# A change to a kernel

A Trainium2 kernel in raw Bass. Each change is traced through the code before it is run; then its result is given, and at the end why.

## The inputs

The reference program's inputs, by name, type and shape:

~~~text
x: float32 [8, 128, 256]
ctx_2048: float32 [8, 128, 256]
L0_attn_W_in: float32 [768, 256]
L0_attn_b_in: float32 [768]
L0_attn_W_out: float32 [256, 256]
L0_attn_b_out: float32 [256]
L0_xattn_W_fc: float32 [256, 256]
L0_xattn_b_fc: float32 [256]
L0_xattn_W_q: float32 [256, 256]
L0_xattn_b_q: float32 [256]
L0_xattn_W_k: float32 [256, 256]
L0_xattn_b_k: float32 [256]
L0_xattn_W_v: float32 [256, 256, 1, 1]
L0_xattn_b_v: float32 [256]
L0_ffn_gate_weight: float32 [64, 256]
L0_ffn_gate_up_weights: float32 [64, 256, 192]
L0_ffn_down_weights: float32 [64, 96, 256]
L1_attn_Wq: float32 [256, 256]
L1_attn_bq: float32 [256]
L1_attn_Wk: float32 [256, 256]
L1_attn_bk: float32 [256]
L1_attn_Wv: float32 [256, 256]
L1_attn_bv: float32 [256]
L1_attn_Wg: float32 [256, 256]
L1_attn_bg: float32 [256]
L1_attn_Wo: float32 [256, 256]
L1_attn_bo: float32 [256]
L1_xattn_Wq: float32 [512, 256]
L1_xattn_Wk: float32 [256, 64]
L1_xattn_Wv: float32 [256, 64]
L1_xattn_Wsk: float32 [256, 64]
L1_xattn_Wsv: float32 [256, 64]
L1_xattn_Wo: float32 [256, 256]
L1_ffn_router_weight: float32 [8, 256]
L1_ffn_gate_up_proj: float32 [8, 352, 256]
L1_ffn_down_proj: float32 [8, 256, 176]
L1_ffn_sh_gate_w: float32 [704, 256]
L1_ffn_sh_up_w: float32 [704, 256]
L1_ffn_sh_down_w: float32 [256, 704]
L1_ffn_shared_gate_w: float32 [1, 256]
~~~

## The kernel

This version passes the check below. Parts that the changes do not touch are left out, as marked.

~~~python
from contextlib import ExitStack
import numpy as np
import concourse.bass as bass
from concourse import mybir
F32 = mybir.dt.float32
F32R = mybir.dt.float32r
BF16 = mybir.dt.bfloat16
ALU = mybir.AluOpType
ACT = mybir.ActivationFunctionType
AX = mybir.AxisListType
P = 128
B = 8
T = B * P
D = 256
C = D // P
VW = 32
DH0, H0 = 16, 16
DH1, KV1, G1 = 8, 8, 4
HALF = 512
# ... lines 20 to 30 left out
def build(nc, a, out):
    ctx = ExitStack()
    with ctx:
        def sb(name, shape, dt=F32):
            return ctx.enter_context(nc.sbuf_tensor(name, shape, dt))
        sems = {}
        def S(name):
            if name not in sems:
                sems[name] = ctx.enter_context(nc.semaphore(name))
            return sems[name]
        loads = {}
        def const(layer, name, dt=F32):
            src = a[name]
# ... lines 44 to 48 left out
        def weight(layer, name):
            src = a[f"{layer}_{name}"]
# ... lines 51 to 59 left out
        W = {}
        XT = const("A", "x_t")
        hmask = const("A", "head_mask")
        causal = const("A2", "causal_bf16", BF16)
        ident16 = const("A2", "ident_bf16", BF16)
        ident = const("A2", "ident")
        X = const("A2", "x_rows")
        CTXT = const("B", "ctx_t")
# ... lines 68 to 75 left out
        assert filled["DE"] <= arena.shape[1]
        loads["D"].append((braw, a["D_brow"]))
# ... lines 78 to 89 stand in the diff
        vE = [sb(f"vE{u}", [P, 3 * KV1 * VW]) for u in range(3)]
        mcol = [sb(f"mcol{u}", [P, 32]) for u in range(2)]
# ... lines 92 to 95 left out
        pT = [sb(f"pT{u}", [P, 1024]) for u in range(2)]
        mx = [sb(f"mx{u}", [P, 8]) for u in range(2)]
        for u in range(2):
            loads["A"].append((v[u], a["A_ones_v"]))
        v3 = [x[:, :].rearrange("p (h w) -> p h w", w=VW)[:, :, 0:DH0] for x in v]
        oT = sb("oT", [P, 2, HALF])
# ... lines 102 to 108 stand in the diff
        agg = [sb(f"agg{u}", [P, 2]) for u in range(2)]
        newton8 = sb("newton8", [P, 5, 8])
        stats8 = sb("stats8", [P, B, 6])
        agg8 = sb("agg8", [P, B, 2])
# ... lines 113 to 119 stand in the diff
        rn = pT[0][:, 0:512]
        re = pT[0][:, 512:1024]
        f = [sb(f"f{u}", [P, 2 * D]) for u in range(2)]
        eg = [supT[u][:, :, :].rearrange("p c q -> p (c q)") for u in range(2)]
# ... lines 124 to 150 left out
        NW = 4
# ... lines 152 to 159 left out
        zero16 = sb("zero16", [P, HALF], BF16)
        ysb = e
        zsb = pT
# ... lines 163 to 169 stand in the diff
        Y = ps[:, 0:4, :]
        GU = [[ps[:, 4 + 2 * t + s, :] for s in range(2)] for t in range(2)]
        def tok(b):
            return bass.ds(b * P, P)
        def bc(ap, axis, n):
            x = ap.unsqueeze(axis)
# ... lines 176 to 188 stand in the diff
            return (L == "F") * per_block * BLOCKS["C"] + n
        EARLY = 5
        BEFORE = {"B": "A", "C": "B", "D": "C", "E": "D", "F": "E"}
        NEXT_IS_MOE = ("B", "E")
        def loaded(eng, layer):
            eng.wait_ge(S(f"{layer}_loaded"), 16 * len(loads[layer]))
        def settle(eng):
            eng.sem_inc(S("settled"), 1)
        def before_done(eng, L):
# ... lines 198 to 226 stand in the diff
            return n if 0 <= n < B else None
# ... lines 228 to 234 left out
        def moe_loads(sp, L):
# ... lines 236 to 238 left out
            def token_weights(x, k):
                runs = P // RUN[L]
                src = combine[L][bass.ds(x * runs, runs)]
                sp.dma_start(wbc[k][:, :], bc(src, 1, RUN[L])).then_inc(S(f"m_t{k}"), 16)
# ... lines 243 to 264 left out
            if L == "C":
                for M in ("D", "E"):
                    for t, src in loads[M]:
                        sp.dma_start(t[tuple(slice(None) for _ in t.shape)], src).then_inc(S(f"{M}_loaded"), 16)
            def refill(j, k):
                done = (j - 1) * (2 * NW) + 2 * k + 2
                sp.wait_ge(S("m_wl"), nm(L, 2, done))
                settle(sp)
                weights(j * NW + k, k)
                sp.wait_ge(S("m_a2"), nm(L, 2, done))
# ... lines 275 to 279 left out
            for k in range(BLOCKS[L] % NW):
# ... lines 281 to 296 stand in the diff
            load_weights("A")
            load_weights("A2")
            load_weights("B")
            moe_loads(sp, "C")
            def spread_queries(b):
                for t in range(2):
                    if b > 0:
                        sp.wait_ge(S("E_qma") if t else S("E_qm"), 4 * b if t else 2 * b)
                    for n, part, have in ((0, qh, "E_qh"), (2, qh, "E_qh"), (1, ql, "E_ql")):
                        sp.wait_ge(S(have), b + 1)
# ... lines 307 to 340 left out
            for h in range(2):
                sp.wait_ge(S("xn"), nb("F", 4 * h + 4))
# ... lines 343 to 345 left out
        def pe_T(pe, dst, w, src):
            for c in range(C):
                for k in range(C):
                    mm = pe.matmul(dst[:, c * P:(c + 1) * P], w[:, k, c * P:(c + 1) * P], src[:, k, :],
                                   start=(k == 0), stop=(k == C - 1))
            return mm
        def pe_rows(pe, dst, w, src):
# ... lines 353 to 482 stand in the diff
                if b > 0:
                    pe.wait_ge(S("D_rb"), 2 * b)
                    pe.wait_ge(S("D_ra"), b)
                    pe.wait_ge(S("D_v"), b)
                for n, w in enumerate(("wqk", "wgv")):
                    pe.matmul(ps[:, n, :], ones33[:, :], brow[:, n * HALF:(n + 1) * HALF], start=True, stop=False)
                    for k in range(C):
                        mm = pe.matmul(ps[:, n, :], XT[:, k, tok(b)], W["D", w][:, k, :], start=False, stop=(k == C - 1))
                    mm.then_inc(S("D_qkps" if n == 0 else "D_gvps"), 1)
            def sums(b):
# ... lines 493 to 502 left out
                for n, rows in enumerate((P // 2, P)):
                    for c in range(C):
                        for r in range(2):
                            k0, v0 = D + c * P + r * 64, c * D + r * P
                            mm = pe.matmul(ps[64 * r:64 * r + 64, 3, (n * C + c) * P:(n * C + c + 1) * P],
                                           f[u][0:rows, k0:k0 + 64], v[u][0:rows, v0:v0 + P], start=True, stop=True,
                                           tile_position=(0, 64 * r), skip_group_check=True)
# ... lines 510 to 543 left out
            def out_T(b):
                pe.wait_ge(S("E_an"), 2 * b + 2)
                for k in range(C):
                    mm = pe.transpose(MB[:, k * P:(k + 1) * P], an[:, k * P:(k + 1) * P], ident[:, :])
                mm.then_inc(S("E_atr"), 1)
            def out_project(b):
                pe.wait_ge(S("E_at"), b + 1)
                pe_rows(pe, MB[:, D:2 * D], W["E", "wo"], aT).then_inc(S("y"), 1)
            def x_T(b):
                pe.wait_ge(S("xn"), nb("E", b + 1))
                for k in range(C):
                    mm = pe.transpose(MB[:, k * P:(k + 1) * P], X[:, b, k * P:(k + 1) * P], ident[:, :])
                mm.then_inc(S("xtr"), 1)
# ... lines 557 to 677 left out
            def out_rows(b, r):
                pe.wait_ge(S("E_ot"), 2 * b + r + 1)
                if r == 0:
                    pe.wait_ge(S("xt"), nb("E", b + 1))
                else:
                    pe.wait_ge(S("E_an"), 2 * b + 1)
                for j in range(G1):
                    mm = pe.transpose(MB[:, j * P:(j + 1) * P], oT[:, r, (j % 2 * 2 + j // 2) * P:(j % 2 * 2 + j // 2 + 1) * P], ident[:, :])
                mm.then_inc(S("E_otr"), 1)
# ... lines 687 to 747 left out
        def pe_logits(pe, L, batches):
            w = 16 if L == "E" else E0
            for b in batches:
                pe.wait_ge(S("xt"), nb(L, b + 2))
                for c in range(C):
                    mm = pe.matmul(ps[:, 0, b * w:(b + 1) * w], XT[:, c, b * P:(b + 1) * P], W[L, "wr"][:, c, :],
                                   start=(c == 0), stop=(c == C - 1))
                mm.then_inc(S(f"{L}_lgps"), 1)
# ... lines 756 to 763 left out
        def pe_moe(pe, L):
# ... lines 765 to 806 left out
            for b in range(B):
                if b % 4 == 0:
                    pe.wait_ge(S("m_yt"), (L == "F") * 2 * C + b // 2 + 2)
# ... lines 810 to 813 left out
            if L == "C":
                for b in range(B):
                    pe.wait_ge(S("xn"), nb(L, b + 1))
                    for c in range(C):
                        mm = pe.transpose(ps[:, 2 * c + b // 4, (b % 4) * P:(b % 4 + 1) * P],
                                          X[:, b, c * P:(c + 1) * P], ident[:, :])
# ... lines 820 to 827 stand in the diff
            pe_moe(pe, "F")
        def act_x(act, L, b, bank):
# ... lines 830 to 889 stand in the diff
                act.wait_ge(S("D_gvps"), b + 1)
# ... lines 891 to 893 left out
                act.activation(eg[b % 2][:, :], ps[:, 1, 0:D], ACT.Exp, scale=-1.0).then_inc(S("D_eg"), 1)
                act.activation(v3[b % 2], ps[:, 1, D:2 * D].rearrange("p (h w) -> p h w", w=DH0), ACT.Copy)\
                   .then_inc(S("D_v"), 1)
            def exponentials(b):
# ... lines 898 to 900 left out
                act.activation(rn[:, :], rr[:, :], ACT.Relu, scale=-1.0).then_inc(S("D_rn"), 1)
                act.wait_ge(S("D_rn"), b + 1)
                act.activation(re[:, :], rn[:, :], ACT.Exp, scale=-1.0).then_inc(S("D_re"), 1)
# ... lines 904 to 924 left out
            def out_T(b):
                act.wait_ge(S("E_atr"), b + 1)
                act.activation(aT[:, :, :].rearrange("p c q -> p (c q)"), MB[:, 0:D], ACT.Copy)\
                   .then_inc(S("E_at"), 1)
# ... lines 929 to 959 left out
            def exps(b, k):
                n = b * STEPS + k
                act.wait_ge(S("E_sts"), n + 1)
                if n >= 8:
                    act.wait_ge(S("E_pv"), (n - 8) // 6 + 1)
                act.activation(PRING[n % 8], TRING[n % 3], ACT.Exp, scale=scale).then_inc(S("E_exp"), 1)
            def outputs(b, r):
                act.wait_ge(S("E_pv"), 2 * b + r + 1)
                if b > 0:
                    act.wait_ge(S("E_otr"), 2 * b - 1 + r)
                act.activation(oT[:, r, :].rearrange("p (x h q) -> p h x q", x=4, h=2),
                               OBK.rearrange("p (h x q) -> p h x q", x=4, h=2), ACT.Copy).then_inc(S("E_ot"), 1)
# ... lines 972 to 1043 left out
        def act_moe(act, L):
# ... lines 1045 to 1065 left out
            if L == "C":
                for h in range(2):
                    act.wait_ge(S("xtr"), nb(L, 4 * h + 4))
                    for c in range(C):
                        act.activation(XT[:, c, h * HALF:(h + 1) * HALF], ps[:, 2 * c + h, :], ACT.Copy)\
# ... lines 1071 to 1077 stand in the diff
            act_router(act, "E")
            act_moe(act, "F")
        def dve_stats(dve, L, b, u):
            dve.wait_ge(S("z"), nb(L, b + 2))
            dve.bn_stats(stats[:, :], z[u][:, :]).then_inc(S("stats"), 1)
# ... lines 1083 to 1157 stand in the diff
                rb3 = rb[:, :].rearrange("p (n two) -> p n two", two=2)
                dve.wait_ge(S("D_qkps"), b + 1)
                dve.tensor_tensor(ra[:, :], ps[:, 0, :], W["D", "cos"][:, :], ALU.mult).then_inc(S("D_ra"), 1)
                dve.tensor_tensor(rb3[:, :, 0], qk3[:, :, 1], W["D", "sin_lo"][:, :], ALU.mult).then_inc(S("D_rb"), 1)
                dve.tensor_tensor(rb3[:, :, 1], qk3[:, :, 0], W["D", "sin_hi"][:, :], ALU.mult).then_inc(S("D_rb"), 1)
# ... lines 1163 to 1166 left out
                dve.tensor_tensor(rr[:, :], ra[:, :], rb[:, :], ALU.add).then_inc(S("D_rr"), 1)
# ... lines 1168 to 1195 left out
            def residual(b):
                dve.wait_ge(S("y"), nb("E", b + 1))
                dve.tensor_tensor(z[b % 2][:, :], MB[:, D:2 * D], X[:, b, :], ALU.add).then_inc(S("z"), 1)
                dve_stats(dve, "E", b, b % 2)
            def normalized(L, b):
                u = b % 2
                dve.wait_ge(S("rstd"), nb(L, b + 1))
                dve.tensor_scalar(X[:, b, :], z[u][:, :], agg[u][:, 0:1], rstd[u][:, :], ALU.subtract, ALU.mult)\
                    .then_inc(S("xn"), 1)
# ... lines 1205 to 1359 left out
        def dve_moe(dve, L):
# ... lines 1361 to 1382 left out
            for h in range(2):
# ... lines 1384 to 1391 left out
                for b in range(4 * h, 4 * h + 4):
                    dve.wait_ge(S("stats"), nb(L, b + 1))
                    dve.bn_aggr(agg8[:, b, :], stats8[:, b, :]).then_inc(S("agg"), 1)
            for b in range(B):
                dve.wait_ge(S("agg"), nb(L, b + 1))
                dve.wait_ge(S("rstd"), nb(L, b // 4 * 4 + 4))
                dve.tensor_scalar(X[:, b, :], zsb[b // 4][:, (b % 4) * D:(b % 4 + 1) * D], agg8[:, b, 0:1],
                                  rstd8[:, b:b + 1], ALU.subtract, ALU.mult).then_inc(S("xn"), 1)
# ... lines 1400 to 1406 stand in the diff
            dve_router(dve, "E")
            dve_moe(dve, "F")
        def newton(pool, L, b, n, var, tmp, y):
            st = S("newton")
            v_, p_, t0, t1, t2 = (tmp[:, k] for k in range(5))
# ... lines 1412 to 1420 left out
            then(pool.tensor_scalar(t2, t1, -0.5, 1.5, ALU.mult, ALU.add), 5)
            pool.tensor_tensor(y, t2, p_, ALU.mult).then_inc(S("rstd"), n)
        def pool_rstd(pool, L, b, u):
# ... lines 1424 to 1468 stand in the diff
                    pool.dma_start(shared[u][96:KR, :], a["E_qrow"].bitcast(F32R)).then_inc(S("alibi_rows"), 16)
                    for t in range(2):
# ... lines 1471 to 1493 left out
        def pool_moe(pool, L):
# ... lines 1495 to 1524 left out
            for h in range(2):
# ... lines 1526 to 1539 stand in the diff
def constants():
    def bf16(x):
        return (np.ascontiguousarray(x, np.float32).view(np.uint32) >> 16).astype(np.uint16)
# ... lines 1543 to 1549 stand in the diff
        return np.where((delta >= 0) & (delta < width), np.float32(0), big)
    early, late, every = np.arange(64), 64 + np.arange(64), np.arange(P)
# ... lines 1552 to 1560 left out
    def ones_col(heads, at):
        row = np.zeros((heads, VW), np.float32)
# ... lines 1563 to 1577 left out
    for row in (-slope[:, None] * pos, slope[:, None] + 0 * pos):
        row = row.astype(np.float32).reshape(KV1, 2, 2, 2, 64).transpose(0, 3, 2, 1, 4).reshape(-1)
# ... lines 1580 to 1600 left out
        head, (e, u), tail = w.shape[:at], w.shape[at:at + 2], w.shape[at + 2:]
# ... lines 1602 to 1604 left out
        nb = BLOCKS[layer]
# ... lines 1606 to 1628 left out
    turn = np.arange(D).reshape(2, 2, 64).transpose(1, 0, 2).reshape(-1)
# ... lines 1630 to 1656 left out
~~~

## The check

Each version is built for the chip and then run in the instruction-level simulator with its race detector on. The run must end, and the outputs must be finite and agree with the reference within bounds. A version can fail by a data race, a semaphore race, a deadlock, NaN or inf, wrong values, a read of memory that it has not written, or a refusal by the build. The simulator fills memory that was never written with NaN and refuses most reads of bytes that still belong to an earlier tile. The race detector takes semaphore waits and drains, with what follows from them, as order. Queue order serves between TensorE's matmuls and transposes, except in the row-tile case below; on another engine it does not order a compute instruction's write after an earlier compute instruction's read, whatever the distance. It also counts as data races, when nothing orders them, two engines on one PSUM bank and 32-partition quadrant, reads included; two matmuls from different row tiles of one tiling mode into one bank and quadrant; and two Pool instructions in which different Q7 cores both read or both write the same 16 partitions, the cores being counted from each operand's start partition. A wait on an engine's compute instruction covers its earlier compute instructions. Most reads of SBUF or PSUM bytes last written under another tensor's name are refused, padding included.

## Change 1, to the kernel above

~~~diff
--- before.py
+++ after.py
@@ -78,12 +78,12 @@
         gmask = const("E", "group_mask")
         smask = [const("E", f"smask{h}_bf16", BF16) for h in range(2)]
         tmask = [const("E", f"tmask{h}_bf16", BF16) for h in range(2)]
-        xs = [sb(f"xs{u}", [P, C, P]) for u in range(2)]
-        cs = [sb(f"cs{u}", [P, C, P]) for u in range(2)]
         refT = [sb(f"refT{u}", [P, C, P]) for u in range(2)]
         supT = [sb(f"supT{u}", [P, C, P]) for u in range(2)]
         qT = [sb(f"qT{u}", [P, C, P]) for u in range(2)]
         kbd = [sb(f"kbd{u}", [P, C, 8, P]) for u in range(2)]
+        k2 = [m[:, 0, 0:2 * C, :].rearrange("p (c s) k -> p c s k", c=C) for m in kbd]
+        bk2 = [sb(f"bk2{L}", [P, C, 2]) for L in "AB"]
         shared = [sb(f"shared{u}", [P, KV1 * G1 * P], F32R) for u in range(3)]
         qm = [m[:, :].rearrange("p (g h q) -> p g h q", g=KV1, h=2) for m in shared]
         kT = [[sb(f"kT{u}{t}", [P, 2 * P], F32R) for t in range(2)] for u in range(3)]
@@ -102,7 +102,7 @@
         rden = sb("rden", [P, 2, 16])
         an = sb("an", [P, D])
         aT = sb("aT", [P, C, P])
-        xb = sb("xb", [P, D])
+        xb = [sb(f"xb{u}", [P, D]) for u in range(2)]
         z1 = sb("zsum", [P, D])
         z = [sb(f"z{u}", [P, D]) for u in range(2)]
         stats = sb("stats", [P, 6])
@@ -113,7 +113,6 @@
         rstd8 = sb("rstd8", [P, B])
         rstd = [sb(f"rstd{u}", [P, 1]) for u in range(2)]
         minus_half = sb("minus_half", [P, 4])
-        xn = [sb(f"xn{u}", [P, D]) for u in range(2)]
         ra = e[0][:, 512:1024]
         rb = e[1][:, 0:512]
         rr = e[1][:, 512:1024]
@@ -163,7 +162,7 @@
         combine = {L: nc.dram_tensor(f"combine_{L}", [BLOCKS[L] * P // RUN[L], T], F32).ap() for L in "CF"}
         shared_row = nc.dram_tensor("shared_row", [1, T], F32).ap()
         ps = ctx.enter_context(nc.psum_tensor("ps", [P, 8, HALF], F32))
-        SLOT = [ps[:, 2 * s:2 * s + 2, :] for s in range(2)]
+        SC = ps[:, 0:4, :].rearrange("p r (c s k) -> p r c s k", c=C, s=2)
         PT = [ps[:, 4 + s, :] for s in range(2)]
         OB = ps[:, 6, :]
         MB = ps[:, 7, :]
@@ -176,13 +175,9 @@
             shape = list(x.shape)
             shape[axis] = n
             return x.to_broadcast(shape)
-        ATTN = ("A", "B", "D", "E")
-        UNITS = {"A": 2, "B": 2}
         ORDER = "ABCDEF"
         def nb(L, n):
             return ORDER.index(L) * B + n
-        def nu(L, n):
-            return sum(UNITS[M] * B for M in ORDER[:ORDER.index(L)] if M in UNITS) + n
         def nh(L, n):
             return (L == "F") * 2 * BLOCKS["C"] + n
         def nm(L, per_block, n):
@@ -198,29 +193,11 @@
             if L in BEFORE:
                 p = BEFORE[L]
                 eng.wait_ge(S("xt"), nb(L, 1))
-                if L == "F":
-                    eng.wait_ge(S("xn"), nb("F", 0))
-                else:
-                    eng.wait_ge(S("xrow"), nb(L, 2))
+                eng.wait_ge(S("xn"), nb(L, 0))
                 if p in NEXT_IS_MOE:
                     eng.wait_ge(S(f"{p}_cT"), 2 if p == "B" else 1)
-        def two_layers(eng, part, turn_L, turn_M, L, M):
-            def turn(fn, x, i, s, *have):
-                fn(s, *((x, i - k) if h else None for k, h in enumerate(have)))
-            def loop(fn, x):
-                with eng.Fori(0, B // 2 - 1) as j:
-                    turn(fn, x, j * 2 + 2, 0, True, True, True)
-                    turn(fn, x, j * 2 + 3, 1, True, True, True)
-            x = part(eng, L)
-            turn(turn_L, x, 0, 0, True, False, False)
-            turn(turn_L, x, 1, 1, True, True, False)
-            loop(turn_L, x)
-            y = part(eng, M)
-            turn_L(0, (y, 0), (x, B - 1), (x, B - 2))
-            turn_M(1, (y, 1), (y, 0), (x, B - 1))
-            loop(turn_M, y)
-            turn(turn_M, y, B, 0, False, True, True)
-            turn(turn_M, y, B + 1, 1, False, False, True)
+        def item(t):
+            return ("A", t) if 0 <= t < B else ("B", t - B) if B <= t < 2 * B else (None, None)
         def first(i):
             return isinstance(i, int) and i == 0
         def at(n):
@@ -281,16 +258,8 @@
                 refill(BLOCKS[L] // NW, k)
         @block.sync
         def _(sp):
-            sp.sem_inc(S("sub"), 2)
             sp.sem_inc(S("z"), 1)
-            sp.sem_inc(S("trb"), 2)
-            sp.sem_inc(S("pca"), 1)
-            sp.sem_inc(S("pcb"), 1)
-            sp.sem_inc(S("pv"), 2)
             sp.sem_inc(S("xt"), 1)
-            sp.sem_inc(S("xrow"), 2)
-            for L in "AB":
-                sp.sem_inc(S(f"{L}_vps"), 2)
             def load_weights(L):
                 for t, src in loads[L]:
                     sp.dma_start(t[tuple(slice(None) for _ in t.shape)], src).then_inc(S(f"{L}_loaded"), 16)
@@ -353,130 +322,126 @@
             for k in range(C):
                 mm = pe.matmul(dst, src[:, k, :], w[:, k, :], start=(k == 0), stop=(k == C - 1))
             return mm
-        def pe_attention(pe, L):
-            U = UNITS[L]
-            loaded(pe, L)
-            def slot(s, n):
-                return SLOT[(1 - s + n) % 2]
-            def project(i, s):
-                pe.wait_ge(S(f"{L}_xs"), i + 1)
-                if L == "B" or not first(i):
-                    pe.wait_ge(S("sub"), nu(L, i * 2 + 1))
-                sl = SLOT[(s + 1) % 2]
+        def pe_self_cross(pe):
+            def context(i):
+                L, b = item(i)
+                if i == B:
+                    loaded(pe, "B")
+                pe.wait_ge(S("xt"), nb("A", b + 2))
+                pe.wait_ge(S("pc"), 4 * i - 4)
+                pe_T(pe, PT[1][:, 0:D], W["B", "wfc"], XT[:, :, tok(b)])
+                pe_T(pe, PT[1][:, D:2 * D], W["B", "wfc"], CTXT[:, :, tok(b)]).then_inc(S("fcps"), 1)
+            def project(i):
+                L, b = item(i)
                 if L == "A":
-                    pe_T(pe, sl[:, 0, 0:D], W[L, "wq"], xs[s])
-                    pe_T(pe, sl[:, 0, D:2 * D], W[L, "wk"], xs[s]).then_inc(S("A_qkps"), 1)
-                if L == "B":
-                    pe_T(pe, sl[:, 0, 0:D], W[L, "wfc"], xs[s])
-                    pe_T(pe, sl[:, 0, D:2 * D], W[L, "wfc"], cs[s]).then_inc(S("B_fcps"), 1)
-            def project2(i, s):
+                    if i > 1:
+                        pe.wait_ge(S("pc"), 4 * i - 4)
+                    if i == 1:
+                        pe.wait_ge(S("v"), 1)
+                    q_, k_, v_ = XT[:, :, tok(b)], XT[:, :, tok(b)], XT[:, :, tok(b)]
+                else:
+                    pe.wait_ge(S("fc"), 4 * b + 4)
+                    q_, k_, v_ = refT[i % 2], supT[i % 2], supT[i % 2]
+                pe_T(pe, PT[0][:, 0:D], W[L, "wq"], q_)
+                pe_T(pe, PT[0][:, D:2 * D], W[L, "wk"], k_).then_inc(S("qkps"), 1)
+                pe_rows(pe, PT[1][:, 0:D], W[L, "wv"], v_).then_inc(S("vps"), 1)
+            def scores(i):
+                L, b = item(i)
+                if i == 0:
+                    loaded(pe, "A2")
+                pe.wait_ge(S("q"), 2 * i + 2)
+                pe.wait_ge(S("kb"), 4 * i + 4)
+                if i > 0:
+                    pe.wait_ge(S("sub"), 2 * i)
                 if L == "A":
-                    pe_rows(pe, SLOT[(s + 1) % 2][:, 1, 0:D], W[L, "wv"], xs[s]).then_inc(S("A_vps"), 1)
-                if L == "B":
-                    sl = SLOT[(s + 1) % 2]
-                    pe.wait_ge(S("B_fc"), i * 4 + 4)
-                    pe_T(pe, sl[:, 1, 0:D], W[L, "wq"], refT[s])
-                    pe_T(pe, sl[:, 1, D:2 * D], W[L, "wk"], supT[s]).then_inc(S("B_qkps"), 1)
-                    pe_rows(pe, sl[:, 0, 0:D], W[L, "wv"], supT[s]).then_inc(S("B_vps"), 1)
-            def scores(b, s, n):
-                g = b * U + n
-                u = 1 - s
-                sl = slot(s, n)
-                if n == 0 and L == "A" and first(b):
-                    loaded(pe, "A2")
-                pe.wait_ge(S(f"{L}_q"), b * 2 + n + 1)
-                pe.wait_ge(S(f"{L}_kbd"), b * 2 + n + 1)
-                if n == 0:
-                    pe.wait_ge(S("sub"), nu(L, g + 2))
+                    for r in range(4):
+                        pe.matmul(ps[:, r, :], ident16[:, :], causal[:, :], start=True, stop=False, skip_group_check=True)
+                for c in range(C):
+                    for r in range(4):
+                        lo = slice(32 * r, 32 * r + 32)
+                        mm = pe.matmul(ps[:, r, c * D:(c + 1) * D], qT[i % 2][lo, c, :], k2[i % 2][lo, c],
+                                       start=(L == "B"), stop=True, tile_position=(32 * r, 0), skip_group_check=True)
+                mm.then_inc(S("sps"), 1)
+            def transposes(i, u):
+                pe.wait_ge(S("exp"), 2 * i + u + 1)
+                if u == 0:
+                    pe.wait_ge(S("q"), 2 * min(i + 2, 2 * B))
+                    pe.wait_ge(S("kb"), 4 * min(i + 2, 2 * B))
+                    pe.wait_ge(S("v"), min(i + 2, 2 * B))
                 else:
-                    pe.wait_ge(S(f"{L}_v"), b + 1)
+                    pe.wait_ge(S("pc"), 4 * i + 2)
                 for h in range(2):
-                    if L == "A":
-                        pe.matmul(sl[:, h, :], ident16[:, :], causal[:, :], start=True, stop=False)
-                    mm = pe.matmul(sl[:, h, :], qT[u][:, n, :], kbd[u][:, n, 4 * h:4 * h + 4, :],
-                                   start=(L == "B"), stop=True)
-                mm.then_inc(S("sps"), 1)
-            def transposes(b, n):
-                g = b * U + n
-                pe.wait_ge(S("exp"), nu(L, g + 1))
-                for h, (free, done) in enumerate((("pca", "tra"), ("pcb", "trb"))):
-                    pe.wait_ge(S(free), nu(L, g + 1))
                     for q in range(4):
-                        at = (h * 4 + q) * P
-                        mm = pe.transpose(PT[h][:, q * P:(q + 1) * P], e[n % 2][:, at:at + P], ident[:, :])
-                    mm.then_inc(S(done), 1)
-            def values(b, s, n):
-                g = b * U + n
-                u = 1 - s
-                pe.wait_ge(S("pca"), nu(L, g + 2))
-                pe.wait_ge(S("pcb"), nu(L, g + 2))
-                if n == 0:
-                    if not (L == "A" and isinstance(b, int) and b == 0):
-                        pe.wait_ge(S("ot"), {"A": 0, "B": B}[L] + b)
-                for h in range(8):
-                    r, blk, head = 32 * (h % 4), 2 * n + h // 4, 8 * n + h
-                    mm = pe.matmul(OB[r:r + VW, blk * P:(blk + 1) * P], v[u][:, head * VW:(head + 1) * VW],
-                                   pT[n % 2][:, h * P:(h + 1) * P], start=True, stop=True,
-                                   tile_position=(0, r))
+                        at_ = (h * 4 + q) * P
+                        mm = pe.transpose(PT[h][:, q * P:(q + 1) * P], e[u][:, at_:at_ + P], ident[:, :])
+                    mm.then_inc(S("tr"), 1)
+            def values(i, u):
+                pe.wait_ge(S("pc"), 4 * i + 2 * u + 2)
+                if u == 0:
+                    pe.wait_ge(S("v"), i + 1)
+                    if i > 0:
+                        pe.wait_ge(S("ot"), i)
+                for c in range(C):
+                    for m in range(4):
+                        head, j = 8 * c + 4 * u + m, (m // 2) * 4 + 2 * c + m % 2
+                        mm = pe.matmul(OB[32 * m:32 * m + 32, (2 * c + u) * P:(2 * c + u + 1) * P],
+                                       v[i % 2][:, head * VW:(head + 1) * VW], pT[u][:, j * P:(j + 1) * P],
+                                       start=True, stop=True, tile_position=(0, 32 * m))
                 mm.then_inc(S("pv"), 1)
-            def out_rows(c, r):
-                pe.wait_ge(S("ot"), {"A": 0, "B": B}[L] + c + r + 1)
-                pe.wait_ge(S("xt"), nb(L, c + 1))
+            def out_rows(i):
+                pe.wait_ge(S("ot"), i + 1)
+                pe.wait_ge(S("z"), i + 1)
+                if i >= 2:
+                    pe.wait_ge(S("xt"), i)
                 for k in range(4):
-                    mm = pe.transpose(MB[:, k * P:(k + 1) * P], oT[:, r, k * P:(k + 1) * P], ident[:, :])
-                mm.then_inc(S(f"{L}_otr"), 1)
-            def out_T(c):
-                pe.wait_ge(S(f"{L}_an"), c + 1)
+                    mm = pe.transpose(MB[:, k * P:(k + 1) * P], oT[:, 0, k * P:(k + 1) * P], ident[:, :])
+                mm.then_inc(S("otr"), 1)
+            def out_T(i):
+                pe.wait_ge(S("an"), i + 1)
                 for k in range(C):
                     mm = pe.transpose(MB[:, k * P:(k + 1) * P], an[:, k * P:(k + 1) * P], ident[:, :])
-                mm.then_inc(S(f"{L}_atr"), 1)
-            def out_project(c):
-                pe.wait_ge(S(f"{L}_at"), c + 1)
-                pe_rows(pe, MB[:, D:2 * D], W[L, "wo"], aT).then_inc(S("y"), 1)
-            def ref_rows(c, s):
-                pe.wait_ge(S("B_an"), c + 1)
+                mm.then_inc(S("A_atr"), 1)
+            def out_project(i):
+                pe.wait_ge(S("A_at"), i + 1)
+                pe_rows(pe, MB[:, D:2 * D], W["A", "wo"], aT).then_inc(S("y"), 1)
+            def ref_rows(i):
+                pe.wait_ge(S("an"), i + 1)
                 for k in range(C):
-                    mm = pe.transpose(MB[:, D + k * P:D + (k + 1) * P], refT[s][:, k, :], ident[:, :])
+                    mm = pe.transpose(MB[:, D + k * P:D + (k + 1) * P], refT[i % 2][:, k, :], ident[:, :])
                 mm.then_inc(S("y"), 1)
-            def x_T(c, s):
-                pe.wait_ge(S("xn"), nb(L, c + 1))
+            def x_T(i):
+                L, b = item(i)
+                pe.wait_ge(S("xn"), i + 1)
+                pe.wait_ge(S("z"), min(i + 3, 2 * B + 1))
                 for k in range(C):
-                    mm = pe.transpose(MB[:, k * P:(k + 1) * P], xn[s][:, k * P:(k + 1) * P], ident[:, :])
+                    mm = pe.transpose(MB[:, k * P:(k + 1) * P], X[:, b, k * P:(k + 1) * P], ident[:, :])
                 mm.then_inc(S("xtr"), 1)
-            return dict(L=L, project=project, project2=project2, scores=scores, transposes=transposes,
-                        values=values, out_rows=out_rows, out_T=out_T, out_project=out_project,
-                        ref_rows=ref_rows, x_T=x_T)
-        def pe_two(s, p, c, f):
-            (P_, pb), (C_, cb), (F_, fb) = (x or (None, None) for x in (p, c, f))
-            if f:
-                F_["out_rows"](fb, 0)
-            if c:
-                C_["scores"](cb, s, 1)
-            if f and F_["L"] == "B":
-                F_["ref_rows"](fb, s)
-            if f and F_["L"] == "A":
-                F_["out_T"](fb)
-            if p:
-                P_["project"](pb, s)
-            if f and F_["L"] == "A":
-                F_["out_project"](fb)
-            if p and P_["L"] == "A":
-                P_["project2"](pb, s)
-            if c:
-                C_["transposes"](cb, 0)
-            if p and P_["L"] == "B":
-                P_["project2"](pb, s)
-            if c:
-                C_["transposes"](cb, 1)
-                C_["values"](cb, s, 0)
-            if p:
-                P_["scores"](pb, 1 - s, 0)
-            if c:
-                C_["values"](cb, s, 1)
-            if f:
-                if not c:
-                    pe_logits(nc.tensor, F_["L"], range(EARLY))
-                F_["x_T"](fb, s)
+            loaded(pe, "A")
+            for t in range(2 * B + 4):
+                (lp, _), (ls, _), (lo, _), (lx, _) = item(t), item(t - 1), item(t - 2), item(t - 4)
+                if lx:
+                    x_T(t - 4)
+                if lp == "B":
+                    context(t)
+                if ls:
+                    scores(t - 1)
+                if lo:
+                    out_rows(t - 2)
+                if lp:
+                    project(t)
+                if lo == "A":
+                    out_T(t - 2)
+                if lo == "B":
+                    ref_rows(t - 2)
+                if ls:
+                    transposes(t - 1, 0)
+                if lo == "A":
+                    out_project(t - 2)
+                if ls:
+                    transposes(t - 1, 1)
+                    values(t - 1, 0)
+                    values(t - 1, 1)
+            pe_logits(pe, "B", range(B))
         LATE = {B + 1: (B - 4,), B + 2: (B - 3, B - 2), B + 3: (B - 1,)}
         def pe_linear_cross(pe):
             def project(b):
@@ -820,8 +785,7 @@
                     mm.then_inc(S("xtr"), 1)
         @block.tensor
         def _(pe):
-            two_layers(pe, pe_attention, pe_two, pe_two, "A", "B")
-            pe_logits(pe, "B", range(EARLY, B))
+            pe_self_cross(pe)
             pe_moe(pe, "C")
             pe_linear_cross(pe)
             pe_logits(pe, "E", range(EARLY, B))
@@ -830,60 +794,69 @@
             act.wait_ge(S("xtr"), nb(L, b + 1))
             act.activation(XT[:, :, tok(b)], bank[:, 0:D].rearrange("p (c q) -> p c q", c=C), ACT.Copy)\
                .then_inc(S("xt"), 1)
-        def act_attention(act, L):
-            U = UNITS[L]
-            scale = 0.25
-            loaded(act, L)
-            def relu(i, s):
-                act.wait_ge(S("B_fcps"), i + 1)
+        def act_self_cross(act):
+            def context(i):
+                L, b = item(i)
+                act.wait_ge(S("fcps"), b + 1)
+                if b >= 2:
+                    act.wait_ge(S("y"), i - 1)
+                    act.wait_ge(S("vps"), i - 1)
                 for n, dst in enumerate((refT, supT)):
                     for c in range(C):
-                        at = n * D + c * P
-                        act.activation(dst[s][:, c, :], SLOT[(s + 1) % 2][:, 0, at:at + P], ACT.Relu,
-                                       bias=W[L, "bfc"][:, c:c + 1]).then_inc(S("B_fc"), 1)
-            def queries(i, s):
-                act.wait_ge(S(f"{L}_qkps"), i + 1)
+                        act.activation(dst[i % 2][:, c, :], PT[1][:, n * D + c * P:n * D + (c + 1) * P], ACT.Relu,
+                                       bias=W["B", "bfc"][:, c:c + 1]).then_inc(S("fc"), 1)
+            def queries_keys(i):
+                L, b = item(i)
+                act.wait_ge(S("qkps"), i + 1)
+                if i >= 2:
+                    act.wait_ge(S("sps"), i - 1)
                 for c in range(C):
-                    act.activation(qT[s][:, c, :], SLOT[(s + 1) % 2][:, 0 if L == "A" else 1, c * P:(c + 1) * P],
-                                   ACT.Identity, bias=W[L, "bq"][:, c:c + 1]).then_inc(S(f"{L}_q"), 1)
-            def exps(b, n):
-                act.wait_ge(S("sub"), nu(L, b * U + n + 3))
-                act.activation(e[n % 2][:, :], e[n % 2][:, :], ACT.Exp, scale=scale).then_inc(S("exp"), 1)
-            def copies(b, n):
-                g = b * U + n
-                act.wait_ge(S("pv"), nu(L, g + 1))
-                for h, (ready, done) in enumerate((("tra", "pca"), ("trb", "pcb"))):
-                    act.wait_ge(S(ready), nu(L, g + 1 + 2 * h))
-                    act.activation(pT[n % 2][:, h * HALF:(h + 1) * HALF], PT[h], ACT.Copy).then_inc(S(done), 1)
-            def outputs(b, r):
-                act.wait_ge(S("pv"), nu(L, b * U + (r + 1) * U + 2))
-                act.activation(oT[:, r, :], OB, ACT.Copy).then_inc(S("ot"), 1)
-            def out_T(c):
-                act.wait_ge(S(f"{L}_atr"), c + 1)
-                act.activation(aT[:, :, :].rearrange("p c q -> p (c q)"), MB[:, 0:D], ACT.Copy)\
-                   .then_inc(S(f"{L}_at"), 1)
-            return dict(L=L, relu=relu, queries=queries, exps=exps, copies=copies, outputs=outputs, out_T=out_T)
-        def act_two(s, p, c, f):
-            (P_, pb), (C_, cb), (F_, fb) = (x or (None, None) for x in (p, c, f))
-            if c:
-                C_["exps"](cb, 0)
-            if f and F_["L"] == "A":
-                F_["out_T"](fb)
-            if p and P_["L"] == "B":
-                P_["relu"](pb, s)
-            if c:
-                C_["exps"](cb, 1)
-            if p and P_["L"] == "A":
-                P_["queries"](pb, s)
-            if c:
-                C_["copies"](cb, 0)
-            if p and P_["L"] == "B":
-                P_["queries"](pb, s)
-            if c:
-                C_["copies"](cb, 1)
-                C_["outputs"](cb, 0)
-            if f:
-                act_x(nc.scalar, F_["L"], fb, MB)
+                    act.activation(qT[i % 2][:, c, :], PT[0][:, c * P:(c + 1) * P], ACT.Identity,
+                                   bias=W[L, "bq"][:, c:c + 1]).then_inc(S("q"), 1)
+                if i % B == 0:
+                    act.wait_ge(S("bk2"), 2 * (i // B) + 2)
+                for c in range(C):
+                    for n in range(2):
+                        act.activation(k2[i % 2][:, c, n, :], PT[0][:, D + c * P:D + (c + 1) * P], ACT.Identity,
+                                       bias=bk2[i // B][:, c, n:n + 1], scale=hmask[:, n:n + 1]).then_inc(S("kb"), 1)
+            def exps(i, u):
+                act.wait_ge(S("sub"), 2 * i + u + 1)
+                act.activation(e[u][:, :], e[u][:, :], ACT.Exp, scale=0.25).then_inc(S("exp"), 1)
+            def copies(i, u):
+                if i > 0:
+                    act.wait_ge(S("pv"), 2 * i - 1 + u)
+                for h in range(2):
+                    act.wait_ge(S("tr"), 4 * i + 2 * u + h + 1)
+                    act.activation(pT[u][:, h * HALF:(h + 1) * HALF], PT[h], ACT.Copy).then_inc(S("pc"), 1)
+            def outputs(i):
+                act.wait_ge(S("pv"), 2 * i + 2)
+                if i > 0:
+                    act.wait_ge(S("otr"), i)
+                act.activation(oT[:, 0, :], OB, ACT.Copy).then_inc(S("ot"), 1)
+            def out_T(i):
+                act.wait_ge(S("A_atr"), i + 1)
+                act.activation(aT[:, :, :].rearrange("p c q -> p (c q)"), MB[:, 0:D], ACT.Copy).then_inc(S("A_at"), 1)
+            loaded(act, "A")
+            for t in range(2 * B + 4):
+                (lp, _), (ls, _), (lo, _), (lx, bx) = item(t), item(t - 1), item(t - 2), item(t - 4)
+                if lo:
+                    outputs(t - 2)
+                if lx:
+                    act_x(act, lx, bx, MB)
+                if lp == "B":
+                    if t == B:
+                        loaded(act, "B")
+                    context(t)
+                if ls:
+                    exps(t - 1, 0)
+                if lp:
+                    queries_keys(t)
+                if lo == "A":
+                    out_T(t - 2)
+                if ls:
+                    exps(t - 1, 1)
+                    copies(t - 1, 0)
+                    copies(t - 1, 1)
         def act_linear_cross(act):
             scale = float(1.0 / np.sqrt(np.float32(DH1)))
             def gates(b):
@@ -1071,7 +1044,7 @@
                            .then_inc(S("xt"), 2)
         @block.scalar
         def _(act):
-            two_layers(act, act_attention, act_two, act_two, "A", "B")
+            act_self_cross(act)
             act_router(act, "B")
             act_moe(act, "C")
             act_linear_cross(act)
@@ -1083,75 +1056,80 @@
             dve.wait_ge(S("stats"), nb(L, b + 1))
             settle(dve)
             dve.bn_aggr(agg[u][:, :], stats[:, :]).then_inc(S("agg"), 1)
-        def dve_x(dve, L, b, u):
-            dve.wait_ge(S("rstd"), nb(L, b + 1))
-            dve.wait_ge(S("xrow"), nb(L, b + 1))
-            dve.tensor_scalar(xn[u][:, :], z[u][:, :], agg[u][:, 0:1], rstd[u][:, :], ALU.subtract, ALU.mult)\
-               .then_inc(S("xn"), 1)
-        def dve_attention(dve, L):
-            U = UNITS[L]
-            loaded(dve, L)
-            def keys(i, s):
-                dve.wait_ge(S(f"{L}_q"), i * 2 + 2)
+        def dve_self_cross(dve):
+            def masked_biases(n):
+                L = "AB"[n]
+                loaded(dve, L)
                 for c in range(C):
-                    at = D + c * P
-                    dve.scalar_tensor_tensor(kbd[s][:, c], bc(SLOT[(s + 1) % 2][:, 0 if L == "A" else 1, at:at + P], 1, 8),
-                                             W[L, "bk"][:, c:c + 1], bc(hmask[:, :], 2, P), ALU.add, ALU.mult)\
-                       .then_inc(S(f"{L}_kbd"), 1)
-            def values(i, s):
-                src = SLOT[(s + 1) % 2][:, 1 if L == "A" else 0, 0:D].rearrange("p (h w) -> p h w", w=DH0)
-                dve.wait_ge(S(f"{L}_vps"), i + 3)
+                    dve.tensor_scalar(bk2[n][:, c, :], hmask[:, 0:2], W[L, "bk"][:, c:c + 1], None, ALU.mult)\
+                       .then_inc(S("bk2"), 1)
+            def unit(i, u):
+                if u == 0:
+                    dve.wait_ge(S("sps"), i + 1)
+                s3 = SC[:, 2 * u:2 * u + 2].rearrange("p r c s k -> p (r c s) k")
+                dve.reduce_max(mx[u][:, :], s3, AX.X).then_inc(S("mx"), 1)
+                dve.wait_ge(S("mx"), 2 * i + u + 1)
+                if i > 0:
+                    dve.wait_ge(S("tr"), 4 * i - 2 + 2 * u)
+                dve.tensor_tensor(e[u][:, :].rearrange("p (h k) -> p h k", h=8), s3, bc(mx[u][:, :], 2, P),
+                                  ALU.subtract).then_inc(S("sub"), 1)
+            def values(i):
+                L, b = item(i)
+                src = PT[1][:, 0:D].rearrange("p (h w) -> p h w", w=DH0)
+                dve.wait_ge(S("vps"), i + 1)
+                if i >= 2:
+                    dve.wait_ge(S("pv"), 2 * i - 2)
                 if L == "A":
-                    dve.tensor_tensor(v3[s], src, W[L, "bv"].rearrange("p (h w) -> p h w", w=DH0), ALU.add)\
-                       .then_inc(S("A_v"), 1)
+                    dve.tensor_tensor(v3[i % 2], src, W[L, "bv"].rearrange("p (h w) -> p h w", w=DH0), ALU.add)\
+                       .then_inc(S("v"), 1)
                 else:
-                    dve.tensor_copy(v3[s], src).then_inc(S("B_v"), 1)
-            def unit(b, s, n):
-                g = b * U + n
-                hn = 8
-                sl = SLOT[(1 - s + n) % 2]
-                s3 = sl.rearrange("p a (h k) -> p (a h) k", k=1024 // hn)
-                dve.wait_ge(S("sps"), nu(L, g + 1))
-                dve.reduce_max(mx[n % 2][:, 0:hn], s3, AX.X).then_inc(S("mx"), 1)
-                dve.wait_ge(S("mx"), nu(L, g + 1))
-                dve.wait_ge(S("trb"), nu(L, g + 1))
-                dve.tensor_tensor(e[n % 2][:, :].rearrange("p (h k) -> p h k", h=hn), s3,
-                                  bc(mx[n % 2][:, 0:hn], 2, 1024 // hn), ALU.subtract).then_inc(S("sub"), 1)
-            def normalize(c, r):
-                dve.wait_ge(S(f"{L}_otr"), c + 1)
+                    dve.tensor_copy(v3[i % 2], src).then_inc(S("v"), 1)
+            def normalize(i):
+                dve.wait_ge(S("otr"), i + 1)
                 o = MB.rearrange("p (h w) -> p h w", w=VW)
                 dve.reciprocal(rden[:, 0, :], o[:, :, DH0]).then_inc(S("rden"), 1)
-                dve.wait_ge(S("rden"), {"A": 0, "B": B}[L] + c + 1)
+                dve.wait_ge(S("rden"), i + 1)
+                if 0 < i < B:
+                    dve.wait_ge(S("A_atr"), i)
+                if i == B:
+                    dve.wait_ge(S("A_atr"), B)
                 dve.tensor_tensor(an[:, :].rearrange("p (h w) -> p h w", w=DH0), o[:, :, 0:DH0],
-                                  bc(rden[:, 0, :], 2, DH0), ALU.mult).then_inc(S(f"{L}_an"), 1)
-            def residual(c, s):
-                dve.wait_ge(S("y"), nb(L, c + 1))
-                dve.wait_ge(S("xb"), c + 1 + B * ATTN.index(L))
+                                  bc(rden[:, 0, :], 2, DH0), ALU.mult).then_inc(S("an"), 1)
+            def residual(i):
+                L, b = item(i)
+                dve.wait_ge(S("y"), i + 1)
+                dve.wait_ge(S("xb"), i + 1)
                 if L == "B":
-                    dve.wait_ge(S("B_an"), c + 1)
+                    dve.wait_ge(S("an"), i + 1)
                     dve.tensor_tensor(z1[:, :], MB[:, D:2 * D], an[:, :], ALU.add).then_inc(S("B_z1"), 1)
-                    dve.wait_ge(S("B_z1"), c + 1)
-                    dve.tensor_tensor(z[s][:, :], z1[:, :], xb[:, :], ALU.add).then_inc(S("z"), 1)
+                    dve.wait_ge(S("B_z1"), b + 1)
+                    dve.tensor_tensor(z[i % 2][:, :], z1[:, :], xb[i % 2][:, :], ALU.add).then_inc(S("z"), 1)
                 else:
-                    dve.tensor_tensor(z[s][:, :], MB[:, D:2 * D], xb[:, :], ALU.add).then_inc(S("z"), 1)
-                dve_stats(dve, L, c, s)
-            return dict(L=L, keys=keys, values=values, unit=unit, normalize=normalize, residual=residual)
-        def dve_two(s, p, c, f):
-            (P_, pb), (C_, cb), (F_, fb) = (x or (None, None) for x in (p, c, f))
-            if c:
-                C_["unit"](cb, s, 0)
-            if f:
-                F_["normalize"](fb, 0)
-            if c:
-                C_["unit"](cb, s, 1)
-            if f:
-                F_["residual"](fb, s)
-            if p:
-                P_["keys"](pb, s)
-            if f:
-                dve_x(nc.vector, F_["L"], fb, s)
-            if p:
-                P_["values"](pb, s)
+                    dve.tensor_tensor(z[i % 2][:, :], MB[:, D:2 * D], xb[i % 2][:, :], ALU.add).then_inc(S("z"), 1)
+                dve_stats(dve, L, b, i % 2)
+            def normalized(i):
+                L, b = item(i)
+                dve.wait_ge(S("rstd"), i + 1)
+                dve.wait_ge(S("xb"), i + 1)
+                dve.tensor_scalar(X[:, b, :], z[i % 2][:, :], agg[i % 2][:, 0:1], rstd[i % 2][:, :],
+                                  ALU.subtract, ALU.mult).then_inc(S("xn"), 1)
+            masked_biases(0)
+            for t in range(2 * B + 3):
+                (lp, _), (ls, _), (lo, _), (lx, _) = item(t), item(t - 1), item(t - 2), item(t - 3)
+                if t == 2:
+                    masked_biases(1)
+                if ls:
+                    unit(t - 1, 0)
+                if lo:
+                    normalize(t - 2)
+                if ls:
+                    unit(t - 1, 1)
+                if lp:
+                    values(t)
+                if lx:
+                    normalized(t - 3)
+                if lo:
+                    residual(t - 2)
         def dve_linear_cross(dve):
             def rotary(b):
                 qk3 = ps[:, 0, :].rearrange("p (n two) -> p n two", two=2)
@@ -1400,7 +1378,7 @@
         @block.vector
         def _(dve):
             dve.memset(zero16[:, :], 0.0).then_inc(S("zero16"), 1)
-            two_layers(dve, dve_attention, dve_two, dve_two, "A", "B")
+            dve_self_cross(dve)
             dve_router(dve, "B")
             dve_moe(dve, "C")
             dve_linear_cross(dve)
@@ -1424,45 +1402,27 @@
             pool.wait_ge(S("agg"), nb(L, b + 1))
             settle(pool)
             newton(pool, L, b, 1, agg[u][:, 1:2], newton8[:, :, 0:1], rstd[u][:, :])
-        def pool_keep(pool, L, b, u):
-            pool.wait_ge(S("xn"), nb(L, b + 1))
-            settle(pool)
-            pool.tensor_copy(X[:, bass.ds(b, 1), :].rearrange("p b d -> p (b d)"), xn[u][:, :])\
-                .then_inc(S("xrow"), 1)
-        def pool_attention(pool, L):
-            loaded(pool, L)
-            if L == "B":
-                pool.wait_ge(S(f"{BEFORE[L]}_vps"), B + 2)
-            def stage(i, s):
-                pool.wait_ge(S(f"{L}_vps"), i + 1)
+        def pool_self_cross(pool):
+            def residual(i):
+                L, b = item(i)
+                if L == "A" and b == 0:
+                    loaded(pool, "A2")
+                if L == "B" and b == 0:
+                    loaded(pool, "B")
+                if i >= 2:
+                    pool.wait_ge(S("z"), i)
+                if L == "B":
+                    pool.wait_ge(S("xn"), b + 1)
                 settle(pool)
-                if L == "A" and isinstance(i, int) and i == 1:
-                    loaded(pool, "A2")
-                if L == "B":
-                    pool.wait_ge(S("xt"), nb(BEFORE[L], i + 2))
-                    settle(pool)
-                if L == "B":
-                    pool.tensor_copy(cs[s][:, :, :], CTXT[:, :, tok(i)])
-                pool.tensor_copy(xs[s][:, :, :], XT[:, :, tok(i)]).then_inc(S(f"{L}_xs"), 1)
-            def residual(c):
-                pool.wait_ge(S("z"), nb(L, c + 1))
-                settle(pool)
-                if L == "B":
-                    pool.wait_ge(S("xrow"), nb(BEFORE[L], c + 3))
-                    settle(pool)
-                row = X[:, bass.ds(c, 1), :].rearrange("p b d -> p (b d)")
-                bias = {"A": "bo", "B": "bv"}[L]
-                pool.tensor_tensor(xb[:, :], row, W[L, bias][:, :], ALU.add).then_inc(S("xb"), 1)
-            return dict(L=L, stage=stage, residual=residual)
-        def pool_turn(s, p, c, f):
-            (P_, pb), (F_, fb) = (x or (None, None) for x in (p, f))
-            if p:
-                P_["stage"](pb, s)
-            if f:
-                F_["residual"](fb)
-            if f:
-                pool_rstd(nc.gpsimd, F_["L"], fb, s)
-                pool_keep(nc.gpsimd, F_["L"], fb, s)
+                pool.tensor_tensor(xb[i % 2][:, :], X[:, b, :], W[L, "bo" if L == "A" else "bv"][:, :], ALU.add)\
+                    .then_inc(S("xb"), 1)
+            loaded(pool, "A")
+            residual(0)
+            for t in range(2, 2 * B + 2):
+                if t - 1 < 2 * B:
+                    residual(t - 1)
+                L, b = item(t - 2)
+                pool_rstd(pool, L, b, t % 2)
         def pool_linear_cross(pool):
             def alibi_rows():
                 for u in range(3):
@@ -1526,14 +1486,11 @@
                 four = slice(4 * h, 4 * h + 4)
                 pool.wait_ge(S("agg"), nb(L, 4 * h + 4))
                 newton(pool, L, 4 * h, 4, agg8[:, four, 1], newton8[:, :, four], rstd8[:, four])
-            if L == "C":
-                pool.wait_ge(S("xn"), nb(L, B))
-                pool.sem_inc(S("xrow"), B)
         @block.gpsimd
         def _(pool):
             pool.memset(minus_half[:, :], -0.5).then_inc(S("half"), 1)
             pool.wait_ge(S("half"), 1)
-            two_layers(pool, pool_attention, pool_turn, pool_turn, "A", "B")
+            pool_self_cross(pool)
             pool_moe(pool, "C")
             pool_linear_cross(pool)
             pool_moe(pool, "F")
@@ -1543,7 +1500,7 @@
     big = np.float32(-1e30)
     q, k = np.arange(P)[:, None], np.arange(P)[None, :]
     c = {}
-    c["head_mask"] = (np.arange(P)[:, None] // DH0 == np.arange(8)[None, :]).astype(np.float32)
+    c["head_mask"] = (np.arange(P)[:, None] % 32 // DH0 == np.arange(2)[None, :]).astype(np.float32)
     c["causal_bf16"] = bf16(np.tile(np.where(k > q, big, np.float32(0)), (1, 4)))
     def window(q, tokens, width):
         delta = q[:, None] - tokens[None, :]
~~~

### Trace

1. Hunks in diff order.
   - Buffers: `xs`, `cs`, `xn` are dropped. `k2` views `kbd`, `bk2A`/`bk2B` are new, and `xb` becomes two buffers.
   - PSUM: `SLOT` becomes `SC` over banks 0-3. PT (4, 5), OB (6) and MB (7) stay.
   - Helpers: `ATTN`, `UNITS`, `nu`, `two_layers` go. `item(t)` maps 0-7 to A and 8-15 to B. `before_done` waits on `xn`.
   - sync: the priming increments go, except `z` and `xt` (1 each).
   - PE, ACT, DVE and Pool: one unrolled loop each over items 0-15, with semaphores `qkps`, `vps`, `fcps`, `fc`, `q`, `kb`, `sps`, `sub`, `exp`, `tr`, `pc`, `pv`, `ot`, `otr`, `an`, `y`, `z`, `xn`, `xt`.
   - Constants: `head_mask` gets two columns by `% 32 // DH0`.

2. Head layout. The mask gives column n where `p % 32 // 16 == n`, so row tile r, half c, column s is head 8c+2r+s. Unit u reads banks 2u and 2u+1, so block j = 4·(r−2u)+2c+s. `values` uses head 8c+4u+m and j = (m//2)*4+2c+m%2, with m = 2(r−2u)+s. These match. The output lands at block 2c+u, partition 32m, which is head 4·(2c+u)+m, the order that `normalize` reads.

3. Do the scores put two row tiles in one bank? Bank r is written only by `tile_position=(32 * r, 0)`, after a full-array causal matmul in A. That is a different tiling mode, and queue order serves. In B both c matmuls have `start=True` in one bank. The Trainium skill's PSUM page says this clears bits and not data; nothing accumulates there, so the c=0 columns survive.

4. New operands. `bk2` is written by DVE after `loaded(dve, L)`. ACT waits `bk2` ≥ 2 at item 0 and ≥ 4 at item 8. The per-partition `scale=hmask[:, n:n+1]` is legal for an ACTIVATE, whose scale may be a pointer operand. `k2` stays under the `kbd` name.

5. Trips t=0 and 1. PE runs project(0), giving `qkps`=1 and `vps`=1. ACT raises `q` to 2 and `kb` to 4; DVE raises `v` to 1. At t=1 scores(0) waits for `q` and `kb`, which also frees bank 4 for project(1). Bank 5 is freed by `if i == 1: pe.wait_ge(S("v"), 1)`. transposes(0,0) waits `q`≥4, `kb`≥8, `v`≥2, so both PT banks have been read. transposes(0,1) waits `pc`≥2.

6. Middle trip of A, t=5: x_T(1), scores(4), out_rows(3), project(5), out_T(3), transposes(4,·). Does x_T(1) write MB while DVE reads it? It waits `z`≥4, which is the initial 1 plus residuals 0 to 2, so residual(2) is over. out_rows(3) waits `xt`≥3, meaning act_x(1) is done (initial 1 plus 2). scores(4) waits `sub`≥8, so units of item 3 have left banks 0-3. project(5) waits `pc`≥16, which is copies of items 0-3. Bank users are ordered here.

7. Reuse on DVE and ACT. e[u]: `tr` ≥ 4i−2+2u is exactly transposes(i−1,u). pT[u]: `pv` ≥ 2i−1+u is values(i−1,u). v: `pv` ≥ 2i−2 covers item i−2. qT and k2: `sps` ≥ i−1 covers scores(i−2). oT: `otr` ≥ i. mx: unit(i) waits `sps` ≥ i+1, and scores(i) waited `sub` ≥ 2i.

8. Same-queue reuse with no direct wait: z, agg and stats. Is residual(i)'s write of z ordered after normalized(i−2)'s read? It waits `y` ≥ i+1; out_project(i) follows out_rows(i), which waits `xt` ≥ i, which follows x_T(i−2) and its `xn` ≥ i−1. The chain holds. For stats, normalized(i−1) waits for `rstd`, which follows `agg` of i−1, before bn_stats(i).

9. Pool: residual(i) waits `z` ≥ i, so residual(i−2) has read that xb. For B it waits `xn` ≥ b+1, so X holds A's result. X is rewritten by normalized(i) after `xb` ≥ i+1.

10. B's first trips. At t=8, PE context(8) waits `xt`≥2 (act_x(0), ACT trip 4) and `pc`≥28 (items 0-6). ACT context(8) has b=0 and skips its inner waits, so `fc` reaches 4 and project(8) passes `fc`≥4. At t=9, b=1 skips them too; `fc` reaches 8, and project(9) needs 8.

11. t=10 is the first trip with `if b >= 2`. What does ACT's context(10) need? `act.wait_ge(S("y"), i - 1)` is `y`≥9, and `vps`≥9. The second is met by project(8). For `y`, out_project of items 0-7 gives 8, and no priming increment of `y` stands in the sync block. The ninth comes from ref_rows(8), whose `.then_inc(S("y"), 1)` follows the transposes of refT.

12. Where is ref_rows(8) in the PE queue? It is called as `if lo == "B": ref_rows(t - 2)`, so at t=10. That trip's order is x_T(6), context(10), scores(9), out_rows(8), project(10), ref_rows(8). project(10) comes first and begins with `pe.wait_ge(S("fc"), 4 * b + 4)`, with b=2: `fc`≥12.

13. Can anything else raise `fc` to 12? Only the four ACT activations of each context increment it: 8 so far, and context(10)'s four stand after the `y`≥9 wait. So PE waits at project(10) for ACT, while ACT waits at context(10) for ref_rows(8), behind project(10) on PE. A wait at the head of a queue holds what follows it; the TensorE's pull-ahead covers only LDWEIGHTS, and MATMULs stay in program order. The circle is closed on every schedule.

14. Could the primed counts be off so that `y` is one higher? DVE residual(i) waits `y` ≥ i+1 and reads the result of exactly item i, and residual(0) waits `y`≥1. That agrees with a count starting at 0. The later E layer waits `y` ≥ nb("E", b+1), the same base.

15. Remaining places. `before_done` for C asks `xt`≥17 and `xn`≥16, which the loops would have given. For D, `xt`≥25 and `xn`≥24 match C's eight increments. Users of these buffers in lines left out cannot be judged here.

16. Weighing. Items 0-7 and the first two B trips are ordered by the waits above, and no race was found before trip 10. There PE holds project(10) for `fc`=12 and ACT holds context(10) for `y`=9, each increment lying behind the other's wait. This is certain and independent of timing. The forecast is a deadlock in the third block of layer B.

Verdict before the run: it deadlocks (chance of passing: 3 in 100).

### Result

The version deadlocked.

~~~text
DeadlockException: Deadlock detected!
simulate(): machine quiescent with 40 timeline(s) still parked — deadlock:
  Core 0: PE waits for ACT, ACT waits for PE.
  The program has branches, so an instruction said to be still to come may never run.
  Core 0: PE is stuck at I-1559 (Matmult, kernel.py:318): fc (Sem161) is 8 and must be >= 12. ACT I-4882 (Activation, kernel.py:806) would add 1, but comes 1 instruction after I-4881, where ACT is stuck; 23 more instruc
~~~

## Trying a fix

Steps 11 to 13 found it: I-1559 on PE is project(10), needing `fc` 12 and seeing 8; I-4881 on ACT is context(10)'s wait, likely `y` ≥ 9, ahead of I-4882. The cut message omits that wait. `ref_rows` must precede `project`; ACT's wait protects refT, so it stays.

~~~diff
--- before.py
+++ after.py
@@ -428,10 +428,10 @@
                 if lo:
                     out_rows(t - 2)
+                if lo == "B":
+                    ref_rows(t - 2)
                 if lp:
                     project(t)
                 if lo == "A":
                     out_T(t - 2)
-                if lo == "B":
-                    ref_rows(t - 2)
                 if ls:
                     transposes(t - 1, 0)
~~~

ref_rows(8) needs only `an` ≥ 9, which DVE reaches after scores(9) and out_rows(8), both ahead of it on PE. Then `y` is 9, context(10) runs and `fc` reaches 12; trips 11 to 15 repeat this. ref_rows still follows out_rows and normalize on MB, and no count changes. The remaining risk is a hidden fault in the later layers, whose left-out lines may still use dropped primings such as `xrow` or `pv`. Chance of passing: 85 in 100.

The patched version failed with a data race.

~~~text
PsumBankConflict: PSUM bank conflict (core 0): PE WRITE(ps) and the earlier Activation READ(ps) both use PSUM bank 7, partitions 0-31, and nothing orders them: the earlier instruction is Activation instruction #263 and engine PE is only synchronized with Activation instructions through #262. Two engines may not access one 2048-byte PSUM bank within the same 32-partition quadrant at the same time, reads included and whether or not their bytes overlap (here partitions 0-127 on Activation and 0-127 on PE): the bank is one single-ported RAM per partition and the hardware does not arbitrate. On trn2 the NEFF runs to completion and NRT reports TRAINIUM_NC_ERROR_TYPE_PSUM_COLLISION (NRT_EXEC_COMPLETED_WITH_ERR, code 1004), a colliding read can return corrupted data and a colliding Activation or DVE write is mostly dropped; measured for every pairing of a PE write, an Activation read or write and a DVE read or write in one block, clean across quadrants and across banks. Order the two with a semaphore wait, or put them on different banks. (neuron-cc's scheduler fences such pairs, in a pass co
~~~

### A second try, on top of the first

The first cause was right; its deadlock is gone and hid this race. ACT issues 15 activations per item of A and 18 per item of B: 264. The last three are the act_x calls of items 13, 14 and 15, so #263 is act_x(14), reading MB, bank 7; #262 is act_x(13). The unordered write is x_T(15). Through trip 17, `out_rows` waits `xt` ≥ i, covering act_x(i-2) before the next x_T. Its last call, for item 15, covers act_x(13). Then x_T(14) and x_T(15) stand with no out_rows between, and x_T waits only for `xn` and `z`. The change's `x_T` lines set this off. With `xt` primed to 1, `xt` ≥ i + 1 means act_x(i-1) is done. Placed in `x_T`, the wait guards every overwrite by `x_T`.

~~~diff
--- before.py
+++ after.py
@@ -413,4 +413,5 @@
                 L, b = item(i)
                 pe.wait_ge(S("xn"), i + 1)
+                pe.wait_ge(S("xt"), i + 1)
                 pe.wait_ge(S("z"), min(i + 3, 2 * B + 1))
                 for k in range(C):
~~~

x_T(15) now waits `xt` ≥ 16, which act_x(14) supplies before PE writes bank 7. No circle arises: act_x(i-1) stands one ACT trip earlier and needs only x_T(i-1), already issued. For item 0 the primed 1 suffices, and in middle trips out_rows asked the same count. The last read, act_x(15), is covered by pe_logits waiting for 17. Left-out lines of the later layers remain the main risk. Chance of passing: 86 in 100.

The patched version passed the check.

The run confirms that both waits are now met, in the check only; the patched version was not run on a chip. The patch cures both faults. From t=10 to 15 the move adds no order before `project(t)`: through `fc` and `y` it already had to wait for `ref_rows(t-2)`. The worries about left-out lines were guesses, not borne out.

## Why change 1 failed

The rule, which follows from in-order queues, is that a wait cannot be met by work queued behind something that waits on it. Before the change, `pe_two` issued `ref_rows` ahead of `project`, and the relu into `refT` waited for `B_fcps`, which the last matmul of `project` raised. The debugging skill page lists unsatisfiable semaphore waits as a cause of hangs, so a chip would be harmed too.

The second fault has its own rule: the last reader of a bank and quadrant must be ordered before the next writer on another engine, also where the stage that carried the wait has ended. Before the change, each turn ran `out_rows(c, 0)`, with its `xt` wait for the previous block, ahead of `x_T(c)`, the last turn included. Two engines meeting in one bank and quadrant is a hardware error by the Trainium skill's PSUM page, so this race matters on a chip as well.

The trace in hindsight. Steps 11 to 13 decided it and hold: `y`≥9 against 8, `fc`≥12 against 8, with the queue order of trip 10. The first run bears out the `fc` figures and the PE-ACT pair.

One omission stands. Step 6 checked `MB` only for trip 5. For i from 1 to 14, `out_rows(i+1)` had already waited `xt`≥i+1 before `x_T(i)`. At t=18 there is no `out_rows(16)`, so `x_T(15)` at t=19 lacked that wait. The second run showed this race, and the patched version adds the wait.

Step 14's doubt about the base of `y` is settled by the deadlock. No deciding step rested on left-out lines, and the pass shows no fault from those that step 15 left open.

To carry over. When a software pipeline's turns are reordered and a buffer-reuse wait names another queue's increment, list that queue's order in the first trip where the wait applies and check that the increment does not stand behind work needing the waiter. In the drain trips, check the waits that a missing stage used to supply.
